# A change to a kernel

A Trainium2 kernel in raw Bass. Each change is traced through the code before it is run; then its result is given, and at the end why.

## The inputs

From the reference program:

~~~python
kernel_name = 'mk_xattn_seq_d1_seqx_r4_17b4b7'
_drawn_inputs = setup_inputs
def setup_inputs(seed: int=0):
    np.random.seed(seed)
    _w = jnp.asarray
    def _rec_inputs():
        import jax
        import jax.numpy as jnp
        _rk = jax.random.key(seed)
        x = -0.000719 + 1.001 * jax.random.normal(jax.random.fold_in(_rk, 1), (8, 512, 320), jnp.float32)
        _lenS = 512 - jax.random.randint(jax.random.fold_in(_rk, 7), (8,), 0, max(1, 512 // 4) + 1, jnp.int32)
        _lenS2 = 512 - jax.random.randint(jax.random.fold_in(_rk, 8), (8,), 0, max(1, 512 // 4) + 1, jnp.int32)
        _ctx_2048P = jax.random.normal(jax.random.fold_in(_rk, 11), (8, 16, 512), jnp.float32)
        _ctx_2048c = jax.random.dirichlet(jax.random.fold_in(_rk, 511), 0.3 * jnp.ones((16,), jnp.float32), (8, 512))
        _ctx_2048t = jnp.einsum('bsk,bkd->bsd', _ctx_2048c, _ctx_2048P)
        _ctx_2048t = _ctx_2048t * jax.lax.rsqrt(jnp.mean(jnp.square(_ctx_2048t)) + 1e-12) * 0.953939
        ctx_2048 = 0.00257118 + 0.99863 * (_ctx_2048t + 0.3 * jax.random.normal(jax.random.fold_in(_rk, 611), (8, 512, 512), jnp.float32))
        fside_S_0 = jax.random.uniform(jax.random.fold_in(_rk, 12), (512,), jnp.float32, 0.0, 0.999706)
        return (x, ctx_2048, fside_S_0)
    x, ctx_2048, fside_S_0 = _rec_inputs()
    def _L0_xattn_setup():
        import jax, jax.numpy as jnp
        import numpy as np
        HEADS = 20
        NUM_TOKENS = 4
        IP_SCALE = 1.0
        SEM_SCALE = 0.5
        RESCALE = 1.0
        EPS = 1e-12
        def _l2norm(x, axis=-1):
            n = jnp.sqrt(jnp.sum(x * x, axis=axis, keepdims=True))
            return x / jnp.maximum(n, EPS)
        key = jax.random.key(seed)
        ks = jax.random.split(key, 10)
        B, S, C = (2, 256, 320)
        T, E = (81, 512)
        inp = {'hidden_states': jax.random.normal(ks[0], (B, S, C), jnp.float32), 'encoder_hidden_states': jax.random.normal(ks[1], (B, T, E), jnp.float32), 'spatial_mask': jax.random.uniform(ks[2], (S,), jnp.float32), 'W_q': jax.random.normal(ks[3], (C, C), jnp.float32) * C ** (-0.5), 'W_k': jax.random.normal(ks[4], (E, C), jnp.float32) * E ** (-0.5), 'W_v': jax.random.normal(ks[5], (E, C), jnp.float32) * E ** (-0.5), 'W_k_ip': jax.random.normal(ks[6], (E, C), jnp.float32) * E ** (-0.5), 'W_v_ip': jax.random.normal(ks[7], (E, C), jnp.float32) * E ** (-0.5), 'W_out': jax.random.normal(ks[8], (C, C), jnp.float32) * C ** (-0.5), 'b_out': jnp.zeros((C,), jnp.float32)}
        return inp
    _L0_xattn_all = _L0_xattn_setup()
    _L0_xattn_in = {k: v for k, v in _L0_xattn_all.items() if k in ('W_q', 'W_k', 'W_v', 'W_k_ip', 'W_v_ip', 'W_out', 'b_out')}
    del _L0_xattn_all
    return {'x': x, 'ctx_2048': ctx_2048, 'fside_S_0': fside_S_0, 'L0_xattn_W_q': _L0_xattn_in['W_q'], 'L0_xattn_W_k': _L0_xattn_in['W_k'], 'L0_xattn_W_v': _L0_xattn_in['W_v'], 'L0_xattn_W_k_ip': _L0_xattn_in['W_k_ip'], 'L0_xattn_W_v_ip': _L0_xattn_in['W_v_ip'], 'L0_xattn_W_out': _L0_xattn_in['W_out'], 'L0_xattn_b_out': _L0_xattn_in['b_out']}
def setup_inputs(seed=0):
    import zlib
    import numpy as np
    out = dict(_drawn_inputs(seed))
    spreads = {'L0_xattn_b_out': (0.0, 0.1)}
    factors = {}
    for name, (base, spread) in spreads.items():
        noise = np.random.default_rng([zlib.crc32(name.encode()), seed]).standard_normal(out[name].shape)
        drawn = base * np.exp(spread * noise) if base else spread * noise
        out[name] = jnp.asarray(drawn.astype(out[name].dtype))
    for name, factor in factors.items():
        out[name] = (out[name] * factor).astype(out[name].dtype)
    return out
~~~

## The kernel

This version passes the check below. Parts that the changes do not touch are left out, as marked.

~~~python
import concourse.bass as bass
from concourse import mybir
from contextlib import ExitStack
def xattn_kernel(
    nc: bass.Bass,
    x: bass.AP,
    ctx: bass.AP,
    spatial_mask: bass.AP,
    w_q: bass.AP,
    w_k: bass.AP,
    w_v: bass.AP,
    w_k_ip: bass.AP,
# ... lines 13 to 16 left out
):
# ... lines 18 to 23 left out
    B, S, C = x.shape
    E = ctx.shape[2]
    N_IP = 4
    T = ctx.shape[1] - N_IP
    H = 20
    D = C // H
# ... lines 30 to 33 left out
    P = 128
    ST = S // P
    TT = 4
    TP = T // TT
    ET = E // P
    CT = [(c, min(P, C - c)) for c in range(0, C, P)]
    NC = len(CT)
    HIP = H * N_IP
    ALLIP = B * N_IP
# ... lines 43 to 47 left out
    U_COLS = [T - TP * k for k in range(TT)]
    GH = [T * k for k in range(TT)]
    UL = [T * TT + sum(U_COLS[:k]) for k in range(TT)]
# ... lines 51 to 53 left out
    HEADS = B * H
    UNITS = HEADS * ST
# ... lines 56 to 63 left out
    with stack:
        def sb(name, shape, dt):
            return stack.enter_context(nc.sbuf_tensor(name, shape, dt))
        def sem(name):
            return stack.enter_context(nc.semaphore(name))
        ident = sb("ident", [P, P], fp32)
        ident16 = sb("ident16", [P, P], fp16)
        ones_row = sb("ones_row", [1, P], fp32)
        headmask = sb("headmask", [P, NC, H], fp32)
        mask_col = sb("mask_col", [P, ST], fp32)
        wq = sb("wq", [P, 2, NC, C], fp16)
        wk = sb("wk", [P, 2, ET, C], fp16)
        wvx = sb("wvx", [P, 2, ET, C + N_IP], fp16)
# ... lines 77 to 82 stand in the diff
        reduced = sb("reduced", [P, HEADS, ST, RCOLS], fp32)
        norms = sb("norms", [P, UNITS], fp32)
        x_sb = sb("x_sb", [P, 2, ST, C], fp32)
        u_sb = sb("u_sb", [TP, 2, U_ALL], fp16)
# ... lines 87 to 98 left out
        work = sb("work", [P, 2 * NC * S], fp32)
        late = sb("late", [P, 2 * NC * 3 * S // 2], fp32)
        parts = late[:, :].bitcast(bf16).rearrange("p (t a s) -> p t a s", t=2 * NC, a=3)
        q_full = work[:, 0:NC * S].rearrange("p (c s) -> p c s", c=NC)
        resid = work[:, NC * S:2 * NC * S].rearrange("p (r s) -> p r s", r=3)
        resid_v = sb("resid_v", [TP, 2, C], fp32)
        sem_raw = sb("sem_raw", [TP, TT, N_IP], fp32)
        sem_res = sb("sem_res", [TP, 2, TT, N_IP], fp32)
# ... lines 107 to 109 left out
        w_sums = sb("w_sums", [P, 3], fp32)
# ... lines 111 to 114 left out
        w_row = sb("w_row", [1, 3], fp32)
# ... lines 116 to 118 left out
        def carve(parts_n, n):
            a = spare[0:parts_n, taken[0]:taken[0] + n]
            taken[0] += n
            assert taken[0] <= HEADS * ST * RCOLS
            return a
        ctx_sb = carve(TP, TT * E).rearrange("p (k e) -> p k e", k=TT)
        ctx_t = carve(P, ET * T).bitcast(fp16).rearrange("p (a e t) -> p a e t", a=2, e=ET)
        x_t = carve(P, NC * S).bitcast(fp16).rearrange("p (a c s) -> p a c s", a=2, c=NC)
        wv_raw = carve(P, ET * C).rearrange("p (e c) -> p e c", e=ET)
# ... lines 128 to 134 stand in the diff
        wq_raw = weight[:, :, :].rearrange("p a t -> p (a t)")[:, 0:NC * C].rearrange("p (m c) -> p m c", m=NC)
        w_squares = [late[:, n * ET * C:(n + 1) * ET * C].rearrange("p (e c) -> p e c", c=C) for n in range(3)]
        ip_squares = late[0:ALLIP, 3 * ET * C:3 * ET * C + E]
        NS, U = 2 * ST * C, H * ST
# ... lines 139 to 144 stand in the diff
        norm_tmp = [over_probs[:, 2 * ST * HIP + n * U:2 * ST * HIP + (n + 1) * U] for n in range(7)]
        ip_stat3 = sb("ip_stat3", [P, 2 * ST * H], fp32)
        ip_probs_t = sb("ip_probs_t", [96, 2, S], fp32)
        over_kip = kip_bd[:, :, :, :].rearrange("p m b c -> p (m b c)")
        y_sb = over_kip[:, 0:ST * C].rearrange("p (s c) -> p s c", s=ST)
        ip_probs = over_kip[:, ST * C:ST * C + 2 * ST * HIP].rearrange("p (a s c) -> p a s c", a=2, s=ST)
        bank = [stack.enter_context(nc.psum_tensor(f"bank{j}", [P, 512], fp32)) for j in range(8)]
        def bank16(j):
            return bank[j][:, :].bitcast(fp16)
        GT_COL = [0, 0, P, 3 * P]
        S_BANK, PT_BANK, Y_BANK, O_BANK = 0, 2, 4, 6
# ... lines 156 to 163 left out
        wout_loaded = sem("wout_loaded")
        w_sums_ready = sem("w_sums_ready")
        w_top_ready = sem("w_top_ready")
        w_root_ready = sem("w_root_ready")
        w_row_ready = sem("w_row_ready")
        w_hi_split = sem("w_hi_split")
        w_split = sem("w_split")
        top_ready = sem("top_ready")
        top_root_ready = sem("top_root_ready")
# ... lines 173 to 178 stand in the diff
        bank_filled = [sem(f"bank_filled{j}") for j in range(8)]
        bank_drained = [sem(f"bank_drained{j}") for j in range(8)]
        x_loaded = sem("x_loaded")
        ctx_loaded = sem("ctx_loaded")
        x_reloaded = [sem(f"x_reloaded{par}") for par in range(2)]
        sumsq_ready = sem("sumsq_ready")
        row_max_ready = sem("row_max_ready")
        scale_row_ready = sem("scale_row_ready")
        q_full_ready = sem("q_full_ready")
        hi_split = sem("hi_split")
        mid_split = sem("mid_split")
        parts_split = sem("parts_split")
# ... lines 191 to 210 left out
        norms_done = sem("norms_done")
        out_filled = sem("out_filled")
        out_drained = sem("out_drained")
# ... lines 214 to 229 left out
        FIRST_USES = [0, 0, 0, 0, 0, 0, 0, 4]
        IP_USES, IP_AFTER = [1, 1, 1, 1, 0, 0, 0, 0], 2
        USES = [3, 3, 3, 3, 3, 3, 3, 4]
        R1 = 3
        RV = 2
# ... lines 235 to 257 stand in the diff
        SPLIT = [(0, 0), (0, 1), (1, 0)]
        IN_TILES = NC + ET
        CONSTS = 13
        def apart(eng):
            eng.sem_inc(unwatched, 1)
        block = stack.enter_context(nc.Block())
        @block.sync
        def _(sp):
# ... lines 266 to 269 left out
            for b in range(B):
                sp.dma_start(ip_rows[b * N_IP:(b + 1) * N_IP, 0, :], ctx[b, T:T + N_IP, :]).then_inc(ip_loaded, 16)
            sp.dma_start(wk_ip, w_k_ip.rearrange("(e p) c -> p e c", p=P)).then_inc(ip_weights_loaded, 16)
            sp.dma_start(wv_ip, w_v_ip.rearrange("(e p) c -> p e c", p=P)).then_inc(ip_weights_loaded, 16)
            def store_batch(b):
                for t in range(2 * NC):
                    c0, cn = CT[t % NC]
                    sp.wait_ge(parts_split, R1 + 2 * NC * b + t + 1)
# ... lines 278 to 285 left out
                sp.wait_ge(bank_drained[GT_JOB[0]], use(GT_JOB, b))
                sp.wait_ge(bank_drained[G_JOB[-1][0]], use(G_JOB[-1], b))
                sp.dma_start(u_parts[b], u_sb[:, 1, :]).then_inc(u_saved, 16)
            def next_batch(b):
                sp.wait_ge(bank_filled[XT_JOB[-1][0]], use(XT_JOB[-1], b))
                sp.dma_start(x_sb[:, 0], x_in[b + 1]).then_inc(x_loaded, 16)
# ... lines 292 to 297 stand in the diff
            def load_u(b, par):
                sp.dma_start(u_sb[:, par, :], u_parts[b]).then_inc(u_loaded, 16)
            def load_heads(b, i, blk, free):
                for r in range(RING):
                    rows = bass.ds(i * (RING * D) + r * D, D)
                    if free:
# ... lines 304 to 342 left out
            sp.wait_ge(bank_filled[XT_JOB[-1][0]], use(XT_JOB[-1], B - 1))
# ... lines 344 to 353 left out
        def _(pool):
            nc.gpsimd.memset(ident[:, :], 0.0).then_inc(consts_made, 1)
            nc.gpsimd.memset(ident16[:, :], 0.0).then_inc(consts_made, 1)
            nc.gpsimd.memset(headmask[:, :, :], 1.0).then_inc(consts_made, 1)
            nc.gpsimd.memset(ones_row[:, :], 1.0).then_inc(consts_made, 1)
# ... lines 359 to 362 left out
            nc.gpsimd.memset(wvx[:, :, :, C:C + N_IP], 0.0).then_inc(consts_made, 1)
# ... lines 364 to 368 left out
            nc.gpsimd.affine_select(out=headmask[:, :, :], in_=headmask[:, :, :], compare_op=ALU.is_ge, fill=0.0,
                                    base=0, pattern=[[P, NC], [-D, H]], channel_multiplier=1).then_inc(consts_made, 1)
            pool.wait_ge(consts_made, 12)
# ... lines 372 to 390 stand in the diff
                    r_k = resid_v[:, k % RV, :].rearrange("p (h d) -> p h d", d=D)
                    pool.wait_ge(bank_drained[j[0]], use(j, b))
                    apart(pool)
                    nc.gpsimd.tensor_copy(v_k[:, :, VW_PART:VW_PART + D], r_k).then_inc(v_mid_split, 1)
                    pool.wait_ge(v_mid_split, TT * b + k + 1)
                    nc.gpsimd.tensor_tensor(v_k[:, :, 2 * VW_PART:2 * VW_PART + D], r_k,
                                            v_k[:, :, VW_PART:VW_PART + D], ALU.subtract).then_inc(v_split, 1)
                pool.wait_ge(v_hi_split, TT * (b + 1))
                apart(pool)
                def sem_part(a):
                    return v_sb[:, :, :, a * VW_PART + D:(a + 1) * VW_PART]
                def to_heads(src):
                    return src.unsqueeze(1).broadcast_to([TP, H, TT, N_IP])
                src = sem_raw[:, :, :]
                for a in range(3):
                    nc.gpsimd.tensor_copy(sem_part(a), to_heads(src)).then_inc(sem_step, 1)
                    if a < 2:
                        pool.wait_ge(sem_step, 5 * b + 2 * a + 1)
                        nc.gpsimd.tensor_tensor(sem_res[:, a], src, sem_part(a)[:, 0, :, :],
                                                ALU.subtract).then_inc(sem_step, 1)
# ... lines 411 to 419 stand in the diff
                nc.gpsimd.tensor_tensor(weight[:, st % 2, :], probs[:, st, :], half_hi[:, st % 2, :], ALU.subtract)\
                  .then_inc(weight_ready, 1)
            def reduce_head(g, slot):
                pool.wait_ge(out_drained, 2 + 2 * g + 2)
                apart(pool)
# ... lines 425 to 443 left out
            pool.wait_ge(head_reduced, 2 + HEADS)
            def step(b, par, free):
                if free:
                    pool.wait_ge(text_t_filled, (NC + 1) * (b - 1))
                    apart(pool)
                    apart(pool)
                pool.wait_ge(inv_sum_ready, b + 1)
                apart(pool)
                red_b = reduced[:, bass.ds(b * H, H), :, 0:D]
                inv_b = inv_sum[:, par, :].rearrange("p (h s) -> p h s", s=ST)
                nc.gpsimd.tensor_tensor(text[:, par].rearrange("p s (h d) -> p h s d", d=D), red_b,
                                        inv_b.unsqueeze(3).broadcast_to([P, H, ST, D]), ALU.mult)\
                  .then_inc(text_ready, 1)
# ... lines 457 to 462 left out
        def _(act):
# ... lines 464 to 472 left out
            def scale_root(b):
                act.wait_ge(top_ready, b + 1)
                nc.scalar.activation(top[:, 1, :], top[:, 0, :], ACT.Sqrt, scale=IN_TOP ** -2).then_inc(top_root_ready, 1)
# ... lines 476 to 492 left out
            def batch(b, first, last):
# ... lines 494 to 511 left out
                def middle(t):
                    j, cn = (Q_JOB + K_JOB)[t], CT[t % NC][1]
                    n = S if t < NC else T
                    act.wait_ge(bank_drained[j[0]], use(j, b))
                    nc.scalar.activation(parts[0:cn, t, 1, 0:n], resid[0:cn, t % R1, 0:n], ACT.Copy).then_inc(mid_split, 1)
                act.wait_ge(parts_saved, 1 + 16 * 2 * NC * b)
                for t in range(2 * NC):
                    j, c0, cn = (Q_JOB + K_JOB)[t], *CT[t % NC]
                    act.wait_ge(bank_filled[j[0]], use(j, b))
                    if t < NC:
                        nc.scalar.activation(q_full[0:cn, t, :], bank[j[0]][0:cn, 0:S], ACT.Identity,
                                             scale=scale[0:cn, Q_COL:Q_COL + 1]).then_inc(q_full_ready, 1)
# ... lines 524 to 534 left out
                for k in range(TT):
                    j = V_JOB[k]
                    v_k = v_sb[:, :, k, :]
                    act.wait_ge(bank_filled[j[0]], use(j, b))
                    nc.scalar.activation(v_k[:, :, 0:D], bank[j[0]][0:TP, 0:C].rearrange("p (h d) -> p h d", d=D), ACT.Identity,
                                         scale=scale[0:TP, V_COL:V_COL + 1])
                    nc.scalar.activation(sem_raw[:, k, :], bank[j[0]][0:TP, C:C + N_IP], ACT.Identity,
                                         scale=scale[0:TP, SEM_COL:SEM_COL + 1]).then_inc(v_hi_split, 1)
                    if k == 0:
                        middle(2 * NC - 1)
                act.wait_ge(bank_filled[IPS_JOB[0]], use(IPS_JOB, b))
                apart(act)
# ... lines 547 to 554 stand in the diff
                    act.wait_ge(bank_filled[j[0]], use(j, b))
                    nc.scalar.activation(u_sb[:, 1, GH[k] + k * TP:GH[k] + T], bank[j[0]][0:TP, 0:n], ACT.Copy,
                                         scale=GRAM_SCALE).then_inc(gram_hi_split, 1)
                    if n > TP:
                        if k >= 2:
# ... lines 560 to 574 stand in the diff
            def exp(v, st, free):
                act.wait_ge(row_max_found, v + 1)
                if free:
                    act.wait_ge(norms_done, v - 1)
                nc.scalar.activation(probs[:, st, :], bank[S_BANK + st % 2][:, 0:T], ACT.Exp, bias=neg_max[:, st:st + 1])\
                  .then_inc(probs_ready, 1)
            def halve(v, st):
                act.wait_ge(probs_ready, v + 1)
                act.wait_ge(weight_ready, v + 1)
                nc.scalar.activation(half_hi[:, st % 2, :], probs[:, st, :], ACT.Copy, scale=0.5).then_inc(half_ready, 1)
# ... lines 585 to 588 left out
            def drain_out(g, pair, slot):
                act.wait_ge(out_filled, 2 * g + pair + 1)
                act.wait_ge(head_reduced, g + 1)
                nc.scalar.activation(out_raw[:, 2 * slot + pair].rearrange("p u c -> p (u c)"),
                                     bank[O_BANK + pair][:, 0:2 * VCOLS], ACT.Copy).then_inc(out_drained, 1)
# ... lines 594 to 605 left out
            with act.Fori(1, HEADS // 2) as g2:
                for slot in range(2):
                    head_steps(2 * g2 + slot, slot, False)
            hi(UNITS - 1, (ST - 1) % 2)
            for pair in range(2):
# ... lines 611 to 639 stand in the diff
                dve.wait_ge(sumsq_ready, (TT + ST) * (b + 1))
                nc.vector.tensor_reduce(row_max[0:TP, 0:1], sumsq[0:TP, 0:TT], AX.X, ALU.max)
                nc.vector.tensor_reduce(row_max[:, 1:2], sumsq[:, TT:TT + ST], AX.X, ALU.max).then_inc(row_max_ready, 1)
            def find_top(job, job_b, b):
                dve.wait_ge(bank_filled[job[0]], use(job, job_b))
                nc.vector.tensor_reduce(top[:, 0, :], bank[job[0]][0:1, 0:2 * P].rearrange("p (a t) -> p a t", a=2), AX.X, ALU.max)\
                  .then_inc(bank_drained[job[0]], 1)
                dve.wait_ge(bank_drained[job[0]], use(job, job_b))
                nc.vector.tensor_scalar(top[:, 0, :], top[:, 0, :], TINY, None, ALU.max).then_inc(top_ready, 1)
            def make_scales(b):
# ... lines 650 to 656 left out
                nc.vector.scalar_tensor_tensor(scale_row[:, 6:7], bound[:, 0:1], 2.0 * PROB_SCALE / GRAM_SCALE, bound[:, 0:1],
                                               ALU.mult, ALU.mult).then_inc(scale_row_ready, 1)
            def spread_scales(job, job_b, b):
                dve.wait_ge(bank_filled[job[0]], use(job, job_b))
# ... lines 661 to 663 left out
            nc.vector.memset(wq_raw[CT[-1][1]:P, NC - 1, :], 0.0).then_inc(wq_padded, 1)
# ... lines 665 to 667 left out
            for n, raw, loaded, count in ((2, wq_raw, wq_loaded, 32), (0, wk_raw, wk_loaded, 16), (1, wv_raw, wv_loaded, 16)):
                dve.wait_ge(loaded, count)
                nc.vector.scalar_tensor_tensor(w_squares[n][:, 0:raw.shape[1], :], raw, 1.0, raw, ALU.mult, ALU.mult,
                                               accum_out=w_sums[:, n:n + 1]).then_inc(w_sums_ready, 1)
# ... lines 672 to 675 left out
            nc.vector.tensor_reduce(w_top[:, 0, :], bank[W_TOP[0]][0:1, 0:3 * P].rearrange("p (a t) -> p a t", a=3), AX.X, ALU.max)\
              .then_inc(bank_drained[W_TOP[0]], 1)
            dve.wait_ge(bank_drained[W_TOP[0]], use(W_TOP, 0))
# ... lines 679 to 681 left out
            nc.vector.reciprocal(w_row[:, :], w_top[:, 1, :]).then_inc(w_row_ready, 1)
            nc.vector.tensor_scalar(w_top[:, 2, 0:1], w_top[:, 1, 0:1], SCALE, None, ALU.mult).then_inc(w_row_ready, 1)
            nc.vector.tensor_copy(w_top[:, 2, 1:2], w_top[:, 1, 1:2]).then_inc(w_row_ready, 1)
            dve.wait_ge(w_row_ready, 3)
            make_scales(0)
            dve.wait_ge(bank_filled[W_SCALE[0]], use(W_SCALE, 0))
            nc.vector.tensor_copy(w_scale[:, :], bank[W_SCALE[0]][:, 0:3]).then_inc(bank_drained[W_SCALE[0]], 1)
# ... lines 689 to 694 left out
            def ip_norms():
# ... lines 696 to 703 left out
                nc.vector.tensor_scalar(ip_stat[:, 5:6], ip_stat[:, 4:5], 0.5, EPS, ALU.mult, ALU.max).then_inc(ip_step, 1)
                dve.wait_ge(ip_step, 5)
                nc.vector.reciprocal(ip_stat[:, 6:7], ip_stat[:, 5:6]).then_inc(ip_step, 1)
                dve.wait_ge(ip_step, 6)
                nc.vector.tensor_scalar(ip_rows[:, 1, :], ip_rows[:, 0, :], ip_stat[:, 6:7], None, ALU.mult).then_inc(ip_step, 1)
            def ip_tokens():
# ... lines 710 to 724 stand in the diff
                    dve.wait_ge(in_hi_split, IN_TILES * b + t + 1)
                    if t < NC:
                        cn = CT[t][1]
                        nc.vector.scalar_tensor_tensor(x_t[0:cn, 1, t, :], bank[j[0]][0:cn, 0:S], scale[0:cn, X_COL:X_COL + 1],
                                                       x_t[0:cn, 0, t, :], ALU.mult, ALU.subtract).then_inc(bank_drained[j[0]], 1)
                    else:
                        nc.vector.scalar_tensor_tensor(ctx_t[:, 1, t - NC, :], bank[j[0]][:, 0:T], scale[:, CTX_COL:CTX_COL + 1],
                                                       ctx_t[:, 0, t - NC, :], ALU.mult, ALU.subtract).then_inc(bank_drained[j[0]], 1)
# ... lines 733 to 736 left out
                def residual(t):
                    j, c0, cn = (Q_JOB + K_JOB)[t], *CT[t % NC]
                    n, col = (S, Q_COL) if t < NC else (T, K_COL)
                    dve.wait_ge(hi_split, 2 * NC * b + t + 1)
                    dve.wait_ge(parts_split, 2 * NC * b + t + 1)
# ... lines 742 to 830 left out
            ELEM = 13
            def elem(b, par, free):
                step = ELEM * b
# ... lines 834 to 866 left out
                nc.vector.tensor_tensor(ip_probs[:, par].rearrange("p s (h n) -> p h s n", n=N_IP),
                                        exp3.rearrange("p (h s) n -> p h s n", s=ST),
                                        stat.rearrange("p (h s) -> p h s", s=ST).unsqueeze(3).broadcast_to([P, H, ST, N_IP]),
                                        ALU.mult).then_inc(ip_probs_ready, 1)
# ... lines 871 to 892 left out
        def _(pe):
            pe.wait_ge(consts_made, CONSTS)
            def row(job, cols, n, i):
                return nc.tensor.transpose(bank[job[0]][0:1, i * P:i * P + n], cols[0:n, i:i + 1], ident[0:n, 0:n])
            def tops(job, job_b, b):
                pe.wait_ge(row_max_ready, b + 1)
                row(job, row_max, P, 0)
                row(job, row_max, P, 1).then_inc(bank_filled[job[0]], 1)
            def scales(job, job_b, b):
                pe.wait_ge(bank_drained[job[0]], use(job, job_b) - 1)
# ... lines 903 to 919 stand in the diff
                    last = nc.tensor.transpose(bank[0][:, e * ALLIP:(e + 1) * ALLIP], ip_rows[:, 0, e * P:(e + 1) * P],
                                               ident[0:ALLIP, 0:ALLIP])
                last.then_inc(bank_filled[0], 1)
                pe.wait_ge(ip_step, 7)
                pe.wait_ge(bank_drained[1], ip_use(1) - 1)
                for e in range(ET):
                    last = nc.tensor.transpose(bank[1][:, e * ALLIP:(e + 1) * ALLIP], ip_rows[:, 1, e * P:(e + 1) * P],
                                               ident[0:ALLIP, 0:ALLIP])
                last.then_inc(bank_filled[1], 1)
                pe.wait_ge(ip_weights_loaded, 32)
                pe.wait_ge(bank_drained[0], ip_use(0))
                for j, w in ((2, wk_ip), (3, wv_ip)):
                    pe.wait_ge(bank_drained[j], ip_use(j) - 1)
                    for m, (c0, cn) in enumerate(CT):
                        for e in range(ET):
# ... lines 935 to 949 stand in the diff
                    if not isinstance(count, int) or count > 0:
                        pe.wait_ge(bank_drained[job[0]], count)
                def products(out, terms):
                    n = 0
                    for stationary, moving in terms:
                        for a, m in SPLIT:
                            n += 1
                            last = nc.tensor.matmul(out, stationary(a), moving(m), start=(n == 1), stop=(n == len(SPLIT) * len(terms)))
# ... lines 958 to 961 left out
                for c, (c0, cn) in enumerate(CT):
                    j = XT_JOB[c]
                    for s in range(ST):
                        last = nc.tensor.transpose(bank[j[0]][0:cn, s * P:(s + 1) * P], x_sb[:, 0, s, c0:c0 + cn], ident[:, :])
                    last.then_inc(bank_filled[j[0]], 1)
                pe.wait_ge(ctx_loaded, 16 * (b + 1))
                for e in range(ET):
                    j = CT_JOB[e]
                    free(j)
                    for k in range(TT):
                        last = nc.tensor.transpose(bank[j[0]][:, k * TP:(k + 1) * TP], ctx_sb[:, k, e * P:(e + 1) * P],
# ... lines 973 to 978 stand in the diff
                    pe.wait_ge(bank_drained[XT_JOB[-1][0]], use(XT_JOB[-1], b))
                    free(j)
                    products(bank[j[0]][0:cn, 0:S],
                             [(lambda a, c=c, rn=rn: wq[0:rn, a, c, c0:c0 + cn], lambda a, c=c, rn=rn: x_t[0:rn, a, c, :])
                              for c, (r0, rn) in enumerate(CT)]).then_inc(bank_filled[j[0]], 1)
                if first:
                    pe.wait_ge(w_split, 2)
                pe.wait_ge(bank_drained[CT_JOB[-1][0]], use(CT_JOB[-1], b))
                for m, (c0, cn) in enumerate(CT):
                    j = K_JOB[m]
                    free(j)
                    products(bank[j[0]][0:cn, 0:T],
                             [(lambda a, e=e: wk[:, a, e, c0:c0 + cn], lambda a, e=e: ctx_t[:, a, e, :])
                              for e in range(ET)]).then_inc(bank_filled[j[0]], 1)
                if first:
                    ip_tokens()
                if first:
                    pe.wait_ge(w_split, 3)
                pe.wait_ge(ip_cols_ready, b + 1)
                for k in range(TT):
                    j = V_JOB[k]
                    free(j)
# ... lines 1001 to 1006 stand in the diff
                    products(bank[j[0]][0:TP, 0:U_COLS[k]],
                             [(lambda a, e=e: ctx_t[:, a, e, k * TP:(k + 1) * TP], lambda a, e=e: ctx_t[:, a, e, k * TP:T])
                              for e in range(ET)]).then_inc(bank_filled[j[0]], 1)
                gram(0)
                free(TOP_JOB)
                if last_batch:
# ... lines 1013 to 1028 stand in the diff
                    pe.sem_inc(bank_filled[SCALE_JOB[0]], 1)
                else:
                    scales(SCALE_JOB, b, b + 1)
                gram(2)
                gram(3)
                free(GT_JOB)
                pe.wait_ge(gram_hi_split, TT * b + TT - 1)
                for k in range(1, TT):
                    for i in range(k):
                        last = nc.tensor.transpose(bank16(GT_JOB[0])[0:TP, GT_COL[k] + i * P:GT_COL[k] + i * P + TP],
# ... lines 1039 to 1045 stand in the diff
            for j in range(8):
                pe.wait_ge(bank_drained[j], end_of_phase1(j))
            def scores(r, st, blk, u, free):
                if st == 0:
                    pe.wait_ge(head_loaded[r], 16 * 10 * (blk + 1))
                if free:
# ... lines 1052 to 1054 left out
            def transposes(st, u):
                pe.wait_ge(probs_ready, u + 1)
                for k in range(TT):
                    last = nc.tensor.transpose(bank[PT_BANK + st % 2][0:TP, k * P:(k + 1) * P],
                                               probs[:, st, k * TP:(k + 1) * TP], ident[:, :])
                last.then_inc(probs_t_filled, 1)
            def unit(j, u, blk, par, ahead):
# ... lines 1062 to 1068 left out
                pe.wait_ge(norms_done, u + 1)
                if st % 2 == 0:
                    pe.wait_ge(out_drained, BLK // 2 * blk + j // 2 + 1)
                for k in range(TT):
# ... lines 1073 to 1075 left out
                    last = nc.tensor.matmul(y[:, k * TP:T], hi_k, u_sb[:, par, UL[k]:UL[k] + U_COLS[k]], start=False,
                                            stop=(k == TT - 1))
                last.then_inc(quad_filled, 1)
                pe.wait_ge(lo_ready, u + 1)
                for k in range(TT):
                    last = nc.tensor.matmul(o, probs_lo[:, st % 2, k * P:(k + 1) * P], v_ring[:, r, k, :], start=False,
                                            stop=(k == TT - 1))
                if st % 2 == 1:
                    last.then_inc(out_filled, 1)
# ... lines 1085 to 1090 left out
            with pe.Fori(0, B // 2 - 1) as pair:
                for par in range(2):
                    pe.wait_ge(u_loaded, 16 * (2 * pair + par + 1))
                    apart(pe)
                    with pe.Fori(0, BLOCKS) as i:
                        heads(BLOCKS * (2 * pair + par) + i, par, False)
            pe.wait_ge(u_loaded, 16 * (B - 1))
            with pe.Fori(0, BLOCKS) as i:
                heads(BLOCKS * (B - 2) + i, 0, False)
            pe.wait_ge(u_loaded, 16 * B)
# ... lines 1101 to 1108 stand in the diff
                    pe.wait_ge(text_t_ready, (NC + 1) * b)
                for c, (c0, cn) in enumerate(CT):
                    for s in range(ST):
                        last = nc.tensor.transpose(bank[c][0:cn, s * P:(s + 1) * P], text[:, par, s, c0:c0 + cn], ident[:, :])
                    last.then_inc(text_t_filled, 1)
                pe.wait_ge(ip_probs_ready, b + 1)
                for s in range(ST):
                    last = nc.tensor.transpose(bank[NC][0:HIP, s * P:(s + 1) * P], ip_probs[:, par, s, :], ident[:, :])
                last.then_inc(text_t_filled, 1)
            def project(b, par, free):
                pe.wait_ge(text_t_ready, (NC + 1) * (b + 1))
                for s in range(ST):
                    if free:
                        pe.wait_ge(y_ready, ST * (b - 1) + s + 1)
                    y = bank[4 + s][:, 0:C]
                    for c, (c0, cn) in enumerate(CT):
                        nc.tensor.matmul(y, text_t[0:cn, par, c, s * P:(s + 1) * P], wout[0:cn, c, :], start=(c == 0), stop=False)
# ... lines 1126 to 1131 stand in the diff
            with pe.Fori(1, B // 2) as pair:
                text_transposes(2 * pair, 0, True)
                project(2 * pair - 1, 1, True)
                text_transposes(2 * pair + 1, 1, True)
                project(2 * pair, 0, True)
# ... lines 1137 to 1154 left out
~~~

## The check

Each version is built for the chip and then run in the instruction-level simulator with its race detector on. The run must end, and the outputs must be finite and agree with the reference within bounds. A version can fail by a data race, a semaphore race, a deadlock, NaN or inf, wrong values, a read of memory that it has not written, or a refusal by the build. The simulator fills memory that was never written with NaN and refuses most reads of bytes that still belong to an earlier tile. The race detector takes semaphore waits and drains, with what follows from them, as order. Queue order serves between TensorE's matmuls and transposes, except in the row-tile case below; on another engine it does not order a compute instruction's write after an earlier compute instruction's read, whatever the distance. It also counts as data races, when nothing orders them, two engines on one PSUM bank and 32-partition quadrant, reads included; two matmuls from different row tiles of one tiling mode into one bank and quadrant; and two Pool instructions in which different Q7 cores both read or both write the same 16 partitions, the cores being counted from each operand's start partition. A wait on an engine's compute instruction covers its earlier compute instructions. Most reads of SBUF or PSUM bytes last written under another tensor's name are refused, padding included.

## Change 1, to the kernel above

~~~diff
--- before.py
+++ after.py
@@ -77,6 +77,7 @@
         wout = sb("wout", [P, NC, C], fp32)
         kip_bd = sb("kip_bd", [P, NC, B, HIP], fp32)
         ip_scores = sb("ip_scores", [P, B, H, ST, N_IP], fp32)
+        vip = sb("vip", [P, NC, ALLIP], fp32)
         vw = sb("vw", [96, B, C], fp32)
         scale = sb("scale", [P, 6], fp32)
         norm_scale = sb("norm_scale", [P, B], fp32)
@@ -128,7 +129,7 @@
         ipn_t = carve(P, ET * ALLIP).bitcast(fp16).rearrange("p (a e i) -> p a e i", a=2, e=ET)
         wk_ip = carve(P, ET * C).rearrange("p (e c) -> p e c", e=ET)
         wv_ip = carve(P, ET * C).rearrange("p (e c) -> p e c", e=ET)
-        vip_bd = carve(P, NC * B * HIP).rearrange("p (m b c) -> p m b c", m=NC, b=B)
+        kip_batch = carve(P, NC * HIP).rearrange("p (m c) -> p m c", m=NC)
         ip_rows = carve(ALLIP, 2 * E).rearrange("p (a e) -> p a e", a=2)
         ip_t = carve(P, ET * ALLIP).rearrange("p (e i) -> p e i", e=ET)
         wk_raw = probs[:, :, :].rearrange("p s t -> p (s t)")[:, 0:ET * C].rearrange("p (e c) -> p e c", e=ET)
@@ -139,6 +140,7 @@
         text = late[:, 0:NS].rearrange("p (a s c) -> p a s c", a=2, s=ST)
         square, root = (late[:, NS + n * UNITS:NS + (n + 1) * UNITS] for n in range(2))
         inv_sum = late[:, NS + 2 * UNITS:NS + 2 * UNITS + 2 * U].rearrange("p (a u) -> p a u", a=2)
+        vip_bd = work[:, 0:NC * B * HIP].rearrange("p (m b c) -> p m b c", m=NC, b=B)
         text_t = work[:, :].rearrange("p (a c s) -> p a c s", a=2, c=NC)
         over_probs = probs[:, :, :].rearrange("p s t -> p (s t)")
         fused, ip_exp = (over_probs[:, n * ST * HIP:(n + 1) * ST * HIP] for n in range(2))
@@ -173,6 +175,10 @@
         in_hi_split = sem("in_hi_split")
         ipn_hi_split = sem("ipn_hi_split")
         ip_cols_ready = sem("ip_cols_ready")
+        kip_ready = sem("kip_ready")
+        vip_bd_ready = sem("vip_bd_ready")
+        vw_filled = sem("vw_filled")
+        vw_ready = sem("vw_ready")
         late_loaded = sem("late_loaded")
         ip_step = sem("ip_step")
         ip_root = sem("ip_root")
@@ -235,23 +241,21 @@
         Q_JOB = [(0, 2), (1, 2), (2, 2)]
         XT_JOB = [(0, 1), (1, 1), (2, 1)]
         CT_JOB = [(3, 1), (4, 1), (5, 1), (6, 1)]
-        TOP_JOB, SCALE_JOB = (7, 1), (7, 3)
+        TOP_JOB, SCALE_JOB = (7, 2), (7, 3)
         W_TOP, TOP_0, W_SCALE, SCALE_0 = (7, -3), (7, -2), (7, -1), (7, 0)
         K_JOB = [(3, 2), (4, 2), (5, 2)]
         V_JOB = [(6, 2), (2, 3), (0, 3), (1, 3)]
-        IPS_JOB = (7, 2)
+        IPS_JOB = (7, 1)
         G_JOB, GT_JOB = [(4, 3), (5, 3), (6, 3), (7, 4)], (3, 3)
         def use(job, b):
             j, n = job
             if isinstance(b, int) and b == 0:
                 return FIRST_USES[j] + n + (IP_USES[j] if n > IP_AFTER else 0)
-            return FIRST_USES[j] + IP_USES[j] + 1 + USES[j] * b + n
+            return FIRST_USES[j] + IP_USES[j] + USES[j] * b + n
         def ip_use(j):
             return FIRST_USES[j] + IP_AFTER + 1
-        def vw_use(j):
-            return FIRST_USES[j] + IP_USES[j] + USES[j] + 1
         def end_of_phase1(j):
-            return FIRST_USES[j] + IP_USES[j] + 1 + USES[j] * B
+            return FIRST_USES[j] + IP_USES[j] + USES[j] * B
         CTX_COL, X_COL, K_COL, V_COL, SEM_COL, Q_COL = range(6)
         IN_TOP = 2.0 ** 14
         GRAM_SCALE = GRAM_TOP / IN_TOP ** 2
@@ -292,6 +296,7 @@
                 sp.wait_ge(bank_filled[CT_JOB[-1][0]], use(CT_JOB[-1], b))
                 sp.dma_start(ctx_sb, ctx_in[b + 1]).then_inc(ctx_loaded, 16)
                 store_batch(b)
+            sp.wait_ge(row_max_ready, 1)
             next_batch(0)
             with sp.Fori(1, B - 1) as b:
                 next_batch(b)
@@ -372,19 +377,34 @@
             nc.gpsimd.affine_select(out=headmask[:, :, :], in_=headmask[:, :, :], compare_op=ALU.is_ge, fill=0.0,
                                     base=D - 1, pattern=[[-P, NC], [D, H]], channel_multiplier=-1)\
               .then_inc(consts_made, 1)
+            def block_diagonal(bd, src):
+                for m, (c0, cn) in enumerate(CT):
+                    tokens = src[0:cn, m, :].rearrange("p (b n) -> p b n", b=B)
+                    last = nc.gpsimd.tensor_tensor(
+                        bd[0:cn, m].rearrange("p b (h n) -> p b h n", n=N_IP), tokens.unsqueeze(2).broadcast_to([cn, B, H, N_IP]),
+                        headmask[0:cn, m, :].unsqueeze(1).unsqueeze(3).broadcast_to([cn, B, H, N_IP]), ALU.mult)
+                return last
             pool.sem_inc(parts_split, R1)
             pool.sem_inc(v_split, RV)
             pool.sem_inc(head_reduced, 2)
             pool.sem_inc(weight_ready, 2)
             for saved in (parts_saved, v_saved, u_saved):
                 pool.sem_inc(saved, 1)
-            def batch(b):
+            def batch(b, first):
                 for t in range(2 * NC):
                     cn = CT[t % NC][1]
                     n = S if t < NC else T
                     pool.wait_ge(mid_split, 2 * NC * b + t + 1)
                     nc.gpsimd.tensor_tensor(parts[0:cn, t, 2, 0:n], resid[0:cn, t % R1, 0:n], parts[0:cn, t, 1, 0:n],
                                             ALU.subtract).then_inc(parts_split, 1)
+                if first:
+                    pool.wait_ge(bank_drained[2], ip_use(2))
+                else:
+                    pool.wait_ge(bank_filled[IPS_JOB[0]], use(IPS_JOB, b - 1))
+                apart(pool)
+                for m, (c0, cn) in enumerate(CT):
+                    last = nc.gpsimd.tensor_copy(kip_batch[0:cn, m, :], kip_bd[0:cn, m, b, :])
+                last.then_inc(kip_ready, 1)
                 for k in range(TT):
                     j = V_JOB[k]
                     v_k = v_sb[:, :, k, :]
@@ -411,9 +431,12 @@
                         pool.wait_ge(sem_step, 5 * b + 2 * a + 2)
                         apart(pool)
                         src = sem_res[:, a]
-            batch(0)
+            batch(0, True)
             with pool.Fori(1, B) as b:
-                batch(b)
+                batch(b, False)
+            pool.wait_ge(bank_filled[IPS_JOB[0]], use(IPS_JOB, B - 1))
+            pool.wait_ge(parts_split, R1 + 2 * NC * B)
+            block_diagonal(vip_bd, vip).then_inc(vip_bd_ready, 1)
             def weigh(v, st):
                 pool.wait_ge(half_ready, v + 1)
                 pool.wait_ge(norms_done, v + 1)
@@ -547,8 +570,6 @@
                 nc.scalar.activation(ip_scores[:, b].rearrange("p h s n -> p s h n"),
                                      bank[IPS_JOB[0]][:, 0:ST * HIP].rearrange("p (s h n) -> p s h n", s=ST, n=N_IP), ACT.Copy)\
                   .then_inc(bank_drained[IPS_JOB[0]], 1)
-                if not last:
-                    scale_root(b + 1)
                 act.wait_ge(u_saved, 1 + 16 * b)
                 for k in range(TT):
                     j, n = G_JOB[k], U_COLS[k]
@@ -560,15 +581,14 @@
                             act.wait_ge(bank_drained[G_JOB[k - 2][0]], use(G_JOB[k - 2], b))
                         nc.scalar.activation(gram_hi2[:, k % 2, 0:n - TP], bank[j[0]][0:TP, TP:n], ACT.Copy,
                                              scale=2.0 * GRAM_SCALE).then_inc(gram_hi2_split, 1)
+                    if k == 0 and not last:
+                        scale_root(b + 1)
                 act.wait_ge(bank_filled[GT_JOB[0]], use(GT_JOB, b))
                 for k in range(1, TT):
                     src = bank16(GT_JOB[0])[0:TP, GT_COL[k]:GT_COL[k] + k * P].rearrange("p (i t) -> p i t", t=P)[:, :, 0:TP]
                     last_copy = nc.scalar.activation(u_sb[:, 1, GH[k]:GH[k] + k * TP].rearrange("p (i t) -> p i t", t=TP), src, ACT.Copy)
                 last_copy.then_inc(bank_drained[GT_JOB[0]], 1)
             batch(0, True, False)
-            for b in range(B):
-                act.wait_ge(bank_filled[b], vw_use(b))
-                nc.scalar.activation(vw[0:HIP, b, :], bank[b][0:HIP, 0:C], ACT.Copy).then_inc(bank_drained[b], 1)
             with act.Fori(1, B - 1) as b:
                 batch(b, False, False)
             batch(B - 1, False, True)
@@ -611,29 +631,38 @@
                 drain_out(HEADS - 1, pair, 1)
             act.wait_ge(square_ready, 1)
             nc.scalar.activation(root, square, ACT.Sqrt).then_inc(root_ready, 1)
-            def step(b, par):
+            def ip_exps(b):
                 act.wait_ge(ip_fused, b + 1)
                 nc.scalar.activation(ip_exp, fused, ACT.Exp, scale=SEM_SCALE).then_inc(ip_exp_ready, 1)
+            def step(b, par):
                 for c, (c0, cn) in enumerate(CT):
                     act.wait_ge(text_t_filled, (NC + 1) * b + c + 1)
                     nc.scalar.activation(text_t[0:cn, par, c, :], bank[c][0:cn, 0:S], ACT.Copy).then_inc(text_t_ready, 1)
                 act.wait_ge(text_t_filled, (NC + 1) * b + NC + 1)
                 nc.scalar.activation(ip_probs_t[0:HIP, par, :], bank[NC][0:HIP, 0:S], ACT.Copy).then_inc(text_t_ready, 1)
-            with act.Fori(0, B // 2) as pair:
+            ip_exps(0)
+            for b in range(B):
+                act.wait_ge(vw_filled, b + 1)
+                nc.scalar.activation(vw[0:HIP, b, :], bank[b][0:HIP, 0:C], ACT.Copy).then_inc(vw_ready, 1)
+            step(0, 0)
+            ip_exps(1)
+            step(1, 1)
+            with act.Fori(1, B // 2) as pair:
                 for par in range(2):
+                    ip_exps(2 * pair + par)
                     step(2 * pair + par, par)
         @block.vector
         def _(dve):
             dve.sem_inc(norms_done, 2)
             dve.sem_inc(out_drained, 2)
             def squares(b):
-                for k in range(TT + ST):
+                for n_done, k in enumerate([*range(TT, TT + ST), *range(TT)]):
                     if k == 0:
                         dve.wait_ge(ctx_loaded, 16 * (b + 1))
                     if k == TT:
                         dve.wait_ge(x_loaded, 16 * (b + 1))
-                    if k >= 2:
-                        dve.wait_ge(sumsq_ready, (TT + ST) * b + k - 1)
+                    if n_done >= 2:
+                        dve.wait_ge(sumsq_ready, (TT + ST) * b + n_done - 1)
                     a, n, pn = (ctx_sb[:, k, :], E, TP) if k < TT else (x_sb[:, 0, k - TT, :], C, P)
                     nc.vector.scalar_tensor_tensor(discard[0:pn, k % 2, 0:n], a, 1.0, a, ALU.mult, ALU.mult,
                                                    accum_out=sumsq[0:pn, k:k + 1]).then_inc(sumsq_ready, 1)
@@ -710,15 +739,18 @@
                 dve.wait_ge(ipn_hi_split, 1)
                 nc.vector.scalar_tensor_tensor(ipn_t[:, 1], bank[1][:, 0:ET * ALLIP].rearrange("p (e i) -> p e i", e=ET), IN_TOP,
                                                ipn_t[:, 0], ALU.mult, ALU.subtract).then_inc(bank_drained[1], 1)
-                for j, bd in ((2, kip_bd), (3, vip_bd)):
-                    dve.wait_ge(bank_filled[j], ip_use(j))
-                    for m, (c0, cn) in enumerate(CT):
-                        src = bank[j][0:cn, m * ALLIP:(m + 1) * ALLIP].rearrange("p (b n) -> p b n", b=B)
-                        last = nc.vector.tensor_tensor(
-                            bd[0:cn, m].rearrange("p b (h n) -> p b h n", n=N_IP),
-                            src.unsqueeze(2).broadcast_to([cn, B, H, N_IP]),
-                            headmask[0:cn, m, :].unsqueeze(1).unsqueeze(3).broadcast_to([cn, B, H, N_IP]), ALU.mult)
-                    last.then_inc(bank_drained[j], 1)
+                dve.wait_ge(bank_filled[2], ip_use(2))
+                for m, (c0, cn) in enumerate(CT):
+                    src = bank[2][0:cn, m * ALLIP:(m + 1) * ALLIP].rearrange("p (b n) -> p b n", b=B)
+                    last = nc.vector.tensor_tensor(
+                        kip_bd[0:cn, m].rearrange("p b (h n) -> p b h n", n=N_IP),
+                        src.unsqueeze(2).broadcast_to([cn, B, H, N_IP]),
+                        headmask[0:cn, m, :].unsqueeze(1).unsqueeze(3).broadcast_to([cn, B, H, N_IP]), ALU.mult)
+                last.then_inc(bank_drained[2], 1)
+                dve.wait_ge(bank_filled[3], ip_use(3))
+                for m, (c0, cn) in enumerate(CT):
+                    last = nc.vector.tensor_copy(vip[0:cn, m, :], bank[3][0:cn, m * ALLIP:(m + 1) * ALLIP])
+                last.then_inc(bank_drained[3], 1)
             def batch(b, first, last):
                 for t in range(IN_TILES):
                     j = (XT_JOB + CT_JOB)[t]
@@ -903,17 +935,18 @@
                 pe.wait_ge(scale_row_ready, 4 * (b + 1))
                 nc.tensor.matmul(bank[job[0]][:, 0:7], ones_row[:, :], scale_row[:, :], start=True, stop=True)\
                   .then_inc(bank_filled[job[0]], 1)
-            pe.wait_ge(w_sums_ready, 3)
-            for i in range(3):
-                last = row(W_TOP, w_sums, P, i)
-            last.then_inc(bank_filled[W_TOP[0]], 1)
-            pe.wait_ge(bank_drained[W_TOP[0]], use(W_TOP, 0))
-            tops(TOP_0, 0, 0)
-            pe.wait_ge(bank_drained[TOP_0[0]], use(TOP_0, 0))
-            pe.wait_ge(w_row_ready, 1)
-            nc.tensor.matmul(bank[W_SCALE[0]][:, 0:3], ones_row[:, :], w_row[:, :], start=True, stop=True)\
-              .then_inc(bank_filled[W_SCALE[0]], 1)
-            scales(SCALE_0, 0, 0)
+            def first_scales():
+                pe.wait_ge(w_sums_ready, 3)
+                for i in range(3):
+                    last = row(W_TOP, w_sums, P, i)
+                last.then_inc(bank_filled[W_TOP[0]], 1)
+                pe.wait_ge(bank_drained[W_TOP[0]], use(W_TOP, 0))
+                tops(TOP_0, 0, 0)
+                pe.wait_ge(bank_drained[TOP_0[0]], use(TOP_0, 0))
+                pe.wait_ge(w_row_ready, 1)
+                nc.tensor.matmul(bank[W_SCALE[0]][:, 0:3], ones_row[:, :], w_row[:, :], start=True, stop=True)\
+                  .then_inc(bank_filled[W_SCALE[0]], 1)
+                scales(SCALE_0, 0, 0)
             def ip_tokens():
                 pe.wait_ge(bank_drained[0], ip_use(0) - 1)
                 for e in range(ET):
@@ -935,15 +968,6 @@
                             last = nc.tensor.matmul(bank[j][0:cn, m * ALLIP:(m + 1) * ALLIP], w[:, e, c0:c0 + cn], ip_t[:, e, :],
                                                     start=(e == 0), stop=(e == ET - 1))
                     last.then_inc(bank_filled[j], 1)
-            def ip_outputs():
-                pe.wait_ge(wout_loaded, 32)
-                pe.wait_ge(bank_drained[3], ip_use(3))
-                for b in range(B):
-                    pe.wait_ge(bank_drained[b], vw_use(b) - 1)
-                    for c, (r0, rn) in enumerate(CT):
-                        last = nc.tensor.matmul(bank[b][0:HIP, 0:C], vip_bd[0:rn, c, b, :], wout[0:rn, c, :],
-                                                start=(c == 0), stop=(c == NC - 1))
-                    last.then_inc(bank_filled[b], 1)
             def batch(b, first, last_batch):
                 def free(job):
                     count = use(job, b) - 1
@@ -973,6 +997,7 @@
                                                    ident[0:TP, 0:TP])
                     last.then_inc(bank_filled[j[0]], 1)
                 if first:
+                    first_scales()
                     pe.wait_ge(w_split, 1)
                 for m, (c0, cn) in enumerate(CT):
                     j = Q_JOB[m]
@@ -1001,6 +1026,15 @@
                     products(bank[j[0]][0:TP, 0:C + N_IP],
                              [(lambda a, e=e: ctx_t[:, a, e, k * TP:(k + 1) * TP], lambda a, e=e: wvx[:, a, e, :])
                               for e in range(ET)]).then_inc(bank_filled[j[0]], 1)
+                free(IPS_JOB)
+                pe.wait_ge(q_full_ready, NC * (b + 1))
+                pe.wait_ge(kip_ready, b + 1)
+                for s in range(ST):
+                    for c, (r0, rn) in enumerate(CT):
+                        h0, h1 = r0 // D * N_IP, (r0 + rn) // D * N_IP
+                        last = nc.tensor.matmul(bank[IPS_JOB[0]][:, s * HIP + h0:s * HIP + h1], q_full[0:rn, c, s * P:(s + 1) * P],
+                                                kip_batch[0:rn, c, h0:h1], start=True, stop=True)
+                last.then_inc(bank_filled[IPS_JOB[0]], 1)
                 def gram(k):
                     j = G_JOB[k]
                     free(j)
@@ -1013,16 +1047,6 @@
                     pe.sem_inc(bank_filled[TOP_JOB[0]], 1)
                 else:
                     tops(TOP_JOB, b, b + 1)
-                free(IPS_JOB)
-                pe.wait_ge(q_full_ready, NC * (b + 1))
-                if first:
-                    pe.wait_ge(bank_drained[2], ip_use(2))
-                for s in range(ST):
-                    for c, (r0, rn) in enumerate(CT):
-                        h0, h1 = r0 // D * N_IP, (r0 + rn) // D * N_IP
-                        last = nc.tensor.matmul(bank[IPS_JOB[0]][:, s * HIP + h0:s * HIP + h1], q_full[0:rn, c, s * P:(s + 1) * P],
-                                                kip_bd[0:rn, c, b, h0:h1], start=True, stop=True)
-                last.then_inc(bank_filled[IPS_JOB[0]], 1)
                 gram(1)
                 if last_batch:
                     free(SCALE_JOB)
@@ -1039,7 +1063,6 @@
                                                    u_sb[:, 1, GH[i] + k * TP:GH[i] + (k + 1) * TP], ident16[0:TP, 0:TP])
                 last.then_inc(bank_filled[GT_JOB[0]], 1)
             batch(0, True, False)
-            ip_outputs()
             with pe.Fori(1, B - 1) as b:
                 batch(b, False, False)
             batch(B - 1, False, True)
@@ -1101,8 +1124,16 @@
             with pe.Fori(0, BLOCKS - 1) as i:
                 heads(BLOCKS * (B - 1) + i, 1, False)
             heads(BLOCKS * B - 1, 1, True)
-            pe.wait_ge(norms_done, 2 + UNITS)
-            pe.wait_ge(out_drained, 2 + 2 * HEADS)
+            pe.wait_ge(wout_loaded, 32)
+            pe.wait_ge(vip_bd_ready, 1)
+            for b in range(B):
+                if b == Y_BANK:
+                    pe.wait_ge(norms_done, 2 + UNITS)
+                    pe.wait_ge(out_drained, 2 + 2 * HEADS)
+                for c, (r0, rn) in enumerate(CT):
+                    last = nc.tensor.matmul(bank[b][0:HIP, 0:C], vip_bd[0:rn, c, b, :], wout[0:rn, c, :],
+                                            start=(c == 0), stop=(c == NC - 1))
+                last.then_inc(vw_filled, 1)
             def text_transposes(b, par, free):
                 pe.wait_ge(text_ready, b + 1)
                 if free:
@@ -1126,6 +1157,7 @@
                     nc.tensor.matmul(y, ip_probs_t[0:HIP + 1, par, s * P:(s + 1) * P], vw[0:HIP + 1, b, :], start=False,
                                      stop=True).then_inc(y_filled, 1)
             pe.wait_ge(late_loaded, 16 * (1 + B))
+            pe.wait_ge(vw_ready, B)
             text_transposes(0, 0, False)
             text_transposes(1, 1, True)
             project(0, 0, False)
~~~

### Trace

1. Hunks in order.
- `vip`, a new [128,3,32] fp32 buffer.
- In the carved part of `reduced`, `kip_batch` (240 columns) replaces `vip_bd` (1920), so `ip_rows` and `ip_t` shift.
- `vip_bd` becomes `work[:, 0:1920]`.
- Four new semaphores: `kip_ready`, `vip_bd_ready`, `vw_filled`, `vw_ready`.
- On bank 7, IPS becomes job 1 and TOP job 2; the `+1` and `vw_use` go.
- SP waits for `row_max_ready` 1 before its first reload.
- Pool gains `block_diagonal`, a kip copy per batch and the final `vip_bd` build.
- ACT moves `scale_root` after gram 0 and the `vw` copies to the tail, where `ip_exps` is split out of `step`.
- DVE reorders `squares` and copies bank 3 into `vip`.
- PE moves `first_scales` behind the batch 0 transposes, IPS before gram 0 and the `vw` products to the end.

2. Job counts.
- Bank 0 in batch 0: XT 1, Q 2, ip 3, V 3+1=4; batch 1 XT is 0+1+3+1=5.
- Bank 4: 1, 2, 3, then 0+0+3+1=4.
- Bank 7: W_TOP 1, TOP_0 2, W_SCALE 3, SCALE_0 4, IPS 5, TOP 6, SCALE 7, gram 8; batch 1 IPS is 4+4+1=9.
- The last batch IPS is 4+28+1=33, and `end_of_phase1(7)` is 4+32=36, its fourth job.
- The removed `+1` was the removed `vw` use of each of the eight banks. The counts are contiguous.

3. Order on bank 7. PE now runs V, IPS, gram 0, then `free(TOP_JOB)`, which waits for ACT's IPS drain. In the last batch `pe.sem_inc(bank_filled[TOP_JOB[0]], 1)` also follows that wait, so the increment to 34 cannot pass the matmul's 33. DVE's matching drain in the last batch is left out; `find_top` as printed waits `bank_filled` at `use(job, job_b)`, which follows the renumbering.

4. Can moving `scale_root` deadlock? ACT gram 0 waits `u_saved` from the previous batch and gram 0's fill; at k=0 the `k >= 2` wait does not apply. PE issues gram 0 before `tops`. The old ACT order required `find_top` to finish before any gram copy, so DVE cannot need a gram copy ahead of `top_ready`. ACT then does gram 0 and `scale_root`, and PE reaches `scales` after gram 1. No cycle shows.

5. `first_scales` after the transposes. The XT and CT transposes in batch 0 use banks 0 to 6 with a needed drain count of 0, while the scale jobs use bank 7. DVE's weight sums and `row_max` need no bank drain, so PE reaches `first_scales`, and only then do the drains of banks 0 to 6 begin. Nothing earlier on PE waits for those drains.

6. Could SP overwrite `x_sb` while DVE is still squaring batch 0? XT being filled no longer implies the squares finished, since `tops` comes later. `sp.wait_ge(row_max_ready, 1)` restores the order: that increment follows a wait for `sumsq_ready` 8. For batch 1 onwards, `tops(TOP_JOB, b, b + 1)` waits `row_max_ready` b+2 before the next XT.

7. `squares` order is k = 4,5,6,7,0,1,2,3. `discard` slots alternate 0,1,0,1,…; the third (n_done=2) waits for 1, the last (n_done=7) for 6, so each slot's earlier writer is complete. `x_loaded` is waited at k=4, the first trip, and `ctx_loaded` at k=0.

8. `kip_batch`, first trip. Pool waits `bank_drained[2]` ≥ `ip_use(2)` = 3, DVE's increment after all three `kip_bd` writes. PE's V job on bank 2 needs that same count, so DVE reaches it before V finishes. Pool reads SBUF only. The copies start at partition 0 and cover 128,128,64 rows, so each Q7 core keeps its own partitions.
- Middle trip b=3: Pool waits IPS of batch 2, 4+8+1=13, so PE has finished reading.
- The last trip waits for 4+24+1=29.
PE reads `[0:rn, c, h0:h1]` after `kip_ready` b+1; all these bytes were written.

9. Does Pool reach that copy in time? It follows the six `parts` subtractions, the sixth of which needs `middle(5)`, run by ACT after V job 0. PE issues all V jobs before waiting for `kip_ready`, and those need bank drains, not Pool's later V work. The chain moves.

10. `vip` is written by DVE with `bank_drained[3]` reaching 3. Pool's wait for the last IPS covers it: PE's batch 0 `free(GT_JOB)` waits for count 3 on bank 3 and precedes batch 7. `headmask`'s final select is covered too, since PE waits `consts_made` 13 first.

11. `vip_bd` in `work`: columns 0 to 1919 cover `q_full` (0 to 1535) and 384 columns of `resid` slot 0. PE's reads of `q_full` end with the IPS fill Pool waits for. Pool's own reads of `resid` end with `parts_split` ≥ 3+48=51. Its earlier waits on `mid_split` cover ACT's `resid` reads and, through them, DVE's residuals. Lines 524 to 534 and 742 onwards are left out, but the printed `hi_split`, `middle` and `parts_split` chain orders their users.

12. `text_t` overlays `vip_bd`. ACT writes it after `text_t_filled`, and PE increments that after all `vw` products in program order. Matmuls complete in program order, as the Trainium skill says of TensorE, so the products' reads are over.

13. Banks 0 to 3 for `vw` have no explicit drain wait; is an ACT or DVE read still live?
- S banks: `transposes` waited for the final `probs_ready`, and `exp` waits `row_max_found`, so both readers finished.
- PT banks: PE's last unit waits `lo_ready`, the low half being formed after the high half.
- Banks 4 to 7 wait at `b == Y_BANK` for `norms_done` 2+UNITS and `out_drained` 2+2·HEADS.
Each is closed before the first write.

14. Tail. ACT copies bank b after `vw_filled` b+1. PE waits `vw_ready` 8 before reusing any bank, so the `text` transposes cannot collide. ACT order is exp 0, eight copies, step 0, exp 1, step 1, then pairs. `ip_exps(0)` needs DVE's `fused`; PE's new products need Pool's early `vip_bd_ready` and `wout_loaded`, neither depending on the tail. Row 80 of `vw` comes under `late_loaded`, still waited for, and ACT writes only rows 0 to 79.

15. Legality and space. Pool touches SBUF only; `vip` is copied from PSUM by DVE. `vip` costs 384 bytes per partition and the carve shrinks. Four semaphores are added. Bitcast views precede the shifted carves.

16. Weighing. Nothing printed fails. The riskiest new access is Pool's write of `vip_bd` over `q_full` and `resid`, closed by the waits on the last IPS fill and on `parts_split` R1 + 2·NC·B. Next is the unguarded-looking reuse of banks 0 to 3, closed by `probs_ready` and `lo_ready`. The forecast is a pass, with some doubt left to the unseen DVE lines on bank 7.

Verdict before the run: it passes the check (chance of passing: 84 in 100).

### Result

The version passed the check.

## Why change 1 passed

A near version failed with a data race:

~~~text
RaceCondition: Single-core race (core 0)
WRITE(x_sb) without proper synchronization with prior op READ(x_sb) which is DVE instruction #2, but this WRITE is only synchronized with DVE instructions through #0. The current op is SDMA packets on HWDGE queue of SP (qSPDynamicHW) engines 0,1,2,3,4,5,6,7,8,9,10,11,12,13,14,15 (#12 on engine 0).
[cut]
~~~

From that version to this one:

~~~diff
--- before.py
+++ after.py
@@ -297,4 +297,5 @@
                 sp.dma_start(ctx_sb, ctx_in[b + 1]).then_inc(ctx_loaded, 16)
                 store_batch(b)
+            sp.wait_ge(row_max_ready, 1)
             next_batch(0)
             with sp.Fori(1, B - 1) as b:
@@ -378,9 +379,9 @@
               .then_inc(consts_made, 1)
             def block_diagonal(bd, src):
-                for m in range(NC):
-                    tokens = src[:, m, :].rearrange("p (b n) -> p b n", b=B)
+                for m, (c0, cn) in enumerate(CT):
+                    tokens = src[0:cn, m, :].rearrange("p (b n) -> p b n", b=B)
                     last = nc.gpsimd.tensor_tensor(
-                        bd[:, m].rearrange("p b (h n) -> p b h n", n=N_IP), tokens.unsqueeze(2).broadcast_to([P, B, H, N_IP]),
-                        headmask[:, m, :].unsqueeze(1).unsqueeze(3).broadcast_to([P, B, H, N_IP]), ALU.mult)
+                        bd[0:cn, m].rearrange("p b (h n) -> p b h n", n=N_IP), tokens.unsqueeze(2).broadcast_to([cn, B, H, N_IP]),
+                        headmask[0:cn, m, :].unsqueeze(1).unsqueeze(3).broadcast_to([cn, B, H, N_IP]), ALU.mult)
                 return last
             pool.sem_inc(parts_split, R1)
@@ -391,10 +392,4 @@
                 pool.sem_inc(saved, 1)
             def batch(b, first):
-                if first:
-                    pool.wait_ge(bank_drained[2], ip_use(2))
-                else:
-                    pool.wait_ge(bank_filled[IPS_JOB[0]], use(IPS_JOB, b - 1))
-                apart(pool)
-                nc.gpsimd.tensor_copy(kip_batch, kip_bd[:, :, b, :]).then_inc(kip_ready, 1)
                 for t in range(2 * NC):
                     cn = CT[t % NC][1]
@@ -403,4 +398,12 @@
                     nc.gpsimd.tensor_tensor(parts[0:cn, t, 2, 0:n], resid[0:cn, t % R1, 0:n], parts[0:cn, t, 1, 0:n],
                                             ALU.subtract).then_inc(parts_split, 1)
+                if first:
+                    pool.wait_ge(bank_drained[2], ip_use(2))
+                else:
+                    pool.wait_ge(bank_filled[IPS_JOB[0]], use(IPS_JOB, b - 1))
+                apart(pool)
+                for m, (c0, cn) in enumerate(CT):
+                    last = nc.gpsimd.tensor_copy(kip_batch[0:cn, m, :], kip_bd[0:cn, m, b, :])
+                last.then_inc(kip_ready, 1)
                 for k in range(TT):
                     j = V_JOB[k]
~~~

The easiest place to break is SP's reload of `x_sb` in `next_batch(0)`, which waits only for `bank_filled[XT_JOB[-1][0]]`. That count shows that PE has finished transposing batch 0, not that DVE has finished squaring it. In the kernel before the change the ordering came from PE's program: `tops(TOP_0, 0, 0)`, with its `pe.wait_ge(row_max_ready, b + 1)`, ran ahead of the batch 0 transposes. The change moves that work into `first_scales()`, called after them, so the XT fill no longer carries it.

The added `sp.wait_ge(row_max_ready, 1)` supplies it. DVE raises `row_max_ready` only after `sumsq_ready` reaches `(TT + ST) * (b + 1)`, which is 8 for batch 0, so DVE's reads of x and ctx for that batch are done; PE's reads of `x_sb` are covered by the XT fill. Later reloads are covered by `tops(TOP_JOB, b, b + 1)`, which precedes the next XT transposes.

The near version lacks this line, added in the first hunk; the other differences are in Pool's code and do not touch `x_sb`. Its message names a WRITE(x_sb) from the SP queue against READ(x_sb) by DVE #2, synchronized only through #0: the batch 1 reload, the first DMA to overwrite an `x_sb` that was already read, against a batch 0 square. The deciding rule, that such a read must be ordered by a semaphore wait before the overwrite, comes from the check and the message.

On a chip. No chip run of this version is shown, and a pass in the simulator leaves that open.

The trace in hindsight. The forecast was right. Step 6 decided it: it asked whether SP could overwrite `x_sb` during the squares, saw that XT being filled no longer implies them finished, and closed this with the added wait and the 8 counts of `sumsq_ready`. Step 13 leaned on left-out lines for the low half being formed after the high half, step 11 for the resid users, and step 3 for DVE's last drains on bank 7. The pass settles those doubts for the simulator only. The final ranking put `vip_bd` in `work` first, while the near failure lay in step 6.

To carry over. When a block with a semaphore wait is moved later on one engine, list every other engine or queue whose wait relied on that block having run first, such as a DMA reload gated by a transpose count, and check that each still waits for all readers of the buffer.
